# A change to a kernel

A Trainium2 kernel in raw Bass. Each change is traced through the code before it is run; then its result is given, and at the end why.

## The inputs

From the reference program:

~~~python
kernel_name = 'mk_gnn_preln_d4_gnn_r8_b7fc9b'
~~~

The reference program's inputs, by name, type and shape:

~~~text
x: float32 [384, 1024]
src: int32 [6144]
dst: int32 [6144]
edge_type_5: int32 [6144]
edge_weight: float32 [6144]
L0_gnn_edge_type_weights: float32 [4]
L0_gnn_wq: float32 [1024, 1024]
L0_gnn_bq: float32 [1024]
L0_gnn_wk: float32 [1024, 1024]
L0_gnn_bk: float32 [1024]
L0_gnn_wv: float32 [1024, 1024]
L0_gnn_bv: float32 [1024]
L0_gnn_wiq: float32 [1024, 1024]
L0_gnn_biq: float32 [1024]
L0_gnn_wik: float32 [1024, 1024]
L0_gnn_bik: float32 [1024]
L0_gnn_wiv: float32 [1024, 1024]
L0_gnn_biv: float32 [1024]
L0_gnn_wo: float32 [1024, 1024]
L0_gnn_bo: float32 [1024]
L1_gnn_W1: float32 [1024, 1500]
L1_gnn_b1: float32 [1500]
L1_gnn_W2: float32 [1500, 1024]
L1_gnn_b2: float32 [1024]
L2_gnn_W_self0: float32 [1024, 1024]
L2_gnn_W_neigh0: float32 [1024, 1024]
L2_gnn_b0: float32 [1024]
L2_gnn_W_self1: float32 [1024, 1024]
L2_gnn_W_neigh1: float32 [1024, 1024]
L2_gnn_b1: float32 [1024]
L3_gnn_bias: float32 [1024]
~~~

## The kernel

This version passes the check below. Parts that the changes do not touch are left out, as marked.

~~~python
from contextlib import ExitStack
import concourse.bass as bass
from concourse import mybir
ALU = mybir.AluOpType
ACT = mybir.ActivationFunctionType
F32 = mybir.dt.float32
F32R = mybir.dt.float32r
I32 = mybir.dt.int32
BF16 = mybir.dt.bfloat16
F16 = mybir.dt.float16
P = 128
BANK = 512
# ... lines 13 to 18 left out
def gnn_stack(nc, x, src, dst, etype, eweight, etw, wq, bq, wk, bk, wv, bv, wiq, biq, wik, bik, wiv, biv,
              wo, bo, w1, b1, w2, b2, wself0, wneigh0, sb0, wself1, wneigh1, sb1, b3, out):
    N, F = x.shape
    NT, KT = N // P, F // P
    E = src.shape[0]
    G = E // P
    MID = w1.shape[1]
    MT = -(-MID // P)
# ... lines 27 to 31 left out
    SLOTS = 4
    AHEAD = 3
    assert G * GROUP_BITS + LOWEST < 254 and E % P == 0 and N == NT * P and D == 64 and KT == 8
    with ExitStack() as ctx:
# ... lines 36 to 39 left out
        x_sb = sb("x_sb", [P, NT, F])
# ... lines 41 to 45 left out
        raw = sb("raw", [P, SLOTS, F])
        ring_hi, ring_lo = (sb(f"ring_{n}", [P, SLOTS, F], F32R) for n in ("hi", "lo"))
# ... lines 48 to 59 left out
        ident = sb("ident", [P, P])
        later = sb("later", [P, P])
        ones = sb("ones", [P, P], F32R)
        ROWS = dict(q=0, iq=8, k=16, ik=24, v=32, iv=40, mid=48, s0=48 + MT)
        NB = ROWS["s0"] + KT
        bias_rows = sb("bias_rows", [NB, P])
# ... lines 66 to 74 left out
        rstd = sb("rstd", [P, NT])
        nshift = sb("nshift", [P, NT])
# ... lines 77 to 82 left out
        ps = ctx.enter_context(nc.psum_tensor("ps", [P, 8, BANK], F32))
        tmp_n = tmp[:, :].rearrange("p (t f) -> p t f", t=NT)
# ... lines 85 to 89 left out
        c_n = [c_act[:, j * NT * F:(j + 1) * NT * F].rearrange("p (t f) -> p t f", t=NT) for j in range(2)]
        q2 = [c_act[:, j * NT * F:(j + 1) * NT * F].rearrange("p (k n) -> p k n", n=N) for j in range(2)]
        k2 = [d_act[:, j * NT * F:(j + 1) * NT * F].rearrange("p (k n) -> p k n", n=N) for j in range(2)]
        m_t = [t[:, 0:MT * N].rearrange("p (k n) -> p k n", n=N) for t in (c_act, d_act)]
        stage_i = mask[0:G, :, :].rearrange("p t n -> p (t n)").bitcast(I32)
        stage = wedge[0:G, :, :].rearrange("p t n -> p (t n)")
        prob_tiles = [tmp[:, j * NT * N:(j + 1) * NT * N] for j in range(2)] + [
            hot[:, :, :, :].rearrange("p s j n -> p (s j n)")[:, 0:2 * NT * N].bitcast(F32)]
        FILL_TILES = [[b[:, j * N:(j + 1) * N] for b in bufs for j in range(n)] + [spare[:, 0:N], spare[:, N:2 * N]]
                      for bufs, n in (((d_act,), 2 * KT), ((a_hi, a_lo), KT))]
        mask_i = mask[:, :, :].bitcast(I32)
        keyeq = wedge[:, 2, 0:P]
# ... lines 102 to 107 stand in the diff
            return buf[0:LASTM if u == U_S0 - 1 else P, u % SLOTS, :]
        def prob(h, t, c=slice(0, N)):
            return prob_tiles[h % AHEAD][:, t * N + c.start:t * N + c.stop]
        def stat(buf, h, t=None):
            c = h % AHEAD * NT
            return buf[:, c:c + NT] if t is None else buf[:, c + t:c + t + 1]
        def wait_normed(eng, n, t):
            if t < NORM_ACT[n]:
# ... lines 116 to 127 stand in the diff
        CONSTS = 10
        PARTS = [(t, slice(c, c + BANK)) for c in range(0, F, BANK) for t in range(NT)]
        PAIR = 2 * P
        PAIRS = KT // 2
        TURN_BANKS = ((6, 7, 5), (5, 3, 7))
        NORM_ACT = (2, 1, 2, NT)
        FILL = 6
        G2 = G - 2 * FILL
        assert G % SLOTS == 0 and G2 % SLOTS == 0
        GU = BANK // P
        U_DUPS = G // GU
        BITS, COUNTS, WEIGHTS = (6, 7, 0), (1, 2, 3), (4, 5, 6)
        assert U_DUPS * GU == G and U_DUPS + 2 <= 2 * KT
        TURNED = [wq, wiq, wk, wik, wv, wiv, wo]
        U_W1 = len(TURNED) * KT
        U_W2 = U_W1 + MT
# ... lines 144 to 147 left out
        assert all(u % SLOTS == 0 for u in (U_W1, U_W2, U_S0, U_N1, U_S1, U_END))
        x_in = [sem(f"x_in{t}") for t in range(NT)]
        ids_in = sem("ids_in")
        bias_in = sem("bias_in")
# ... lines 152 to 154 left out
        landed = [sem(f"landed{s}") for s in range(SLOTS)]
        consts = sem("consts")
        turned_up = sem("turned_up")
        w_hi = sem("w_hi")
        w_lo = sem("w_lo")
        w_used = sem("w_used")
# ... lines 161 to 223 left out
        m_hi = sem("m_hi")
        m_lo = sem("m_lo")
        z_up = sem("z_up")
        z_hi = sem("z_hi")
        z_lo = sem("z_lo")
        s_up = sem("s_up")
        s_added = sem("s_added")
        h_up = sem("h_up")
        f_up = sem("f_up")
        block = ctx.enter_context(nc.Block())
        @block.sync
        def _(sp_):
# ... lines 236 to 256 stand in the diff
            def free_raw(u):
                if isinstance(u, int) and u >= U_W1 + SLOTS:
                    eng.wait_ge(w_hi, u - 3)
                    eng.wait_ge(w_lo, u - 3)
                else:
# ... lines 262 to 273 stand in the diff
                free_raw(u)
                eng.dma_start(raw[:, s, :].rearrange("p (k c) -> p k c", c=P)[:, :, 0:width],
                              w[:, o * P:o * P + width].rearrange("(k p) c -> p k c", p=P)).then_inc(landed[s], 16)
            def load_rows(w, k, u):
                s = u % SLOTS
                rows = min(P, w.shape[0] - k * P)
                free_raw(u)
                eng.dma_start(raw[0:rows, s, :], w[k * P:k * P + rows, :]).then_inc(landed[s], 16)
            for o in range(MT):
                load_cols(w1, o, U_W1 + o)
            for k in range(MT):
                load_rows(w2, k, U_W2 + k)
# ... lines 286 to 299 left out
            for t in range(NT):
                eng.wait_ge(xb_ready, 3 * NT + 2 * t + 2)
                eng.dma_start(out[t * P:(t + 1) * P, N:F], x_sb[:, t, N:F]).then_inc(out_done, 16)
            for t in range(NT):
                eng.wait_ge(x4_ready, t + 1)
                eng.dma_start(out[t * P:(t + 1) * P, 0:N], x_sb[:, t, 0:N]).then_inc(out_done, 16)
            eng.wait_ge(out_done, 2 * 16 * NT)
        @block.gpsimd
        def _(eng):
            eng.memset(bias_rows[:, :], 0.0).then_inc(consts, 1)
            eng.iota(iota_i[:, 0:P], pattern=[[1, P]], base=0, channel_multiplier=-1).then_inc(consts, 1)
            eng.wait_ge(consts, 2)
            eng.tensor_scalar(ident[:, :], iota_i[:, 0:P], 0.0, None, ALU.is_equal).then_inc(consts, 1)
# ... lines 313 to 327 left out
            def fill_rows(chunk):
                for j in range(FILL):
# ... lines 330 to 332 left out
                    eng.tensor_scalar(rows[1], iota[:, :], idx[:, 0, g:g + 1], as32(wt_hi[:, g:g + 1]),
# ... lines 334 to 336 left out
            def add_row(n):
                eng.wait_ge(brow_in, 16 * (n + 1))
                for t in range(NT):
                    wait_normed(eng, n, t)
                    eng.tensor_tensor(x_sb[:, t, :], x_sb[:, t, :], brow, ALU.add).then_inc(xb_ready, 1)
# ... lines 342 to 345 left out
            eng.tensor_tensor(sp[:, 1, :], sp[:, 3, :], sp[:, 1, :], ALU.subtract).then_inc(soft_step, 1)
# ... lines 347 to 377 left out
            for t in range(NT):
                d = adj[:, t, t * P:(t + 1) * P]
                eng.tensor_tensor(d, as32(d), ident[:, :], ALU.add).then_inc(adj_ready, 1)
# ... lines 381 to 383 left out
            eng.wait_ge(w_used, U_W2)
            fill_rows(1)
            eng.wait_ge(h_up, HALF * NT)
            for t in range(NT):
                d = adj[:, t, t * P:(t + 1) * P]
                eng.tensor_tensor(d, as32(d), ident[:, :], ALU.subtract).then_inc(adj_ready, 1)
            add_row(2)
            eng.wait_ge(brow_in, 16 * 4)
            for t in range(NT):
                wait_normed(eng, 3, t)
                for c in (slice(0, N), slice(N, F)):
                    eng.tensor_tensor(x_sb[:, t, c], x_sb[:, t, c], brow[:, c], ALU.add).then_inc(xb_ready, 1)
        @block.scalar
        def _(eng):
            def hi_of_unit(u, s, slot_free=True):
# ... lines 399 to 412 stand in the diff
                    eng.activation(rstd[:, t:t + 1], mv[:, t, 1:2], ACT.Sqrt).then_inc(std_up, 1)
                root(0)
                for t in range(NT):
                    if t + 1 < NT:
# ... lines 417 to 423 stand in the diff
                    wait_normed(eng, n, t)
                    eng.activation(dst[0][:, t, c], tmp_n[:, t, c], ACT.Relu).then_inc(n_hi, 1)
            def turn_hi(n, tiles, dst):
                banks = TURN_BANKS[n // KT]
                for k in range(tiles):
                    eng.wait_ge(t_up, n + k + 1)
                    b = banks[k % 3]
                    eng.activation(dst[0][:, k:k + 1, :], ps[:, b:b + 1, 0:N], ACT.Relu).then_inc(t_hi, 1)
            norms(0)
            hi_of_unit(0, 0)
            turn_hi(0, KT, a_t)
            hi_of_unit(1, 1)
            eng.wait_ge(turned_small, 1)
            eng.activation(bias[:, :], ps[:, 7, 0:NB], ACT.Copy).then_inc(small_read, 1)
            eng.wait_ge(turned_small, 2)
            eng.activation(idx[:, :, :], ps[:, 6, 0:5 * G].rearrange("p (a g) -> p a g", a=5), ACT.Copy)\
               .then_inc(small_read, 1)
            eng.wait_ge(small_read, 1)
            def weigh(n, s):
                g1 = bass.ds(n, 1)
                if s % 2 == 0:
                    eng.activation(hot_wl[:, s, :], hot[:, s, 2, :], ACT.Copy, scale=wt_lo[:, g1])
                eng.activation(hot_wh[:, s, :], hot[:, s, 2, :], ACT.Copy, scale=as32(wt_hi[:, g1])).then_inc(weighed, 1)
            def edges_out():
# ... lines 448 to 450 left out
                with eng.Fori(1, G2 // SLOTS) as i:
# ... lines 452 to 456 left out
                eng.activation(wedge[:, 1, :], ps[:, WEIGHTS[1], 0:N], ACT.Copy).then_inc(wedge_ready, 1)
# ... lines 458 to 461 left out
            def softplus_steps():
                eng.wait_ge(soft_step, 1)
                eng.activation(sp[:, 1, :], sp[:, 1, :], ACT.Exp, scale=-1.0).then_inc(soft_step, 1)
                eng.wait_ge(soft_step, 2)
                eng.activation(sp[:, 2, :], sp[:, 1, :], ACT.Ln, bias=1.0).then_inc(soft_step, 1)
            def turned_out(L, u, o, s):
                eng.wait_ge(w_used, u + 1)
                src_ = ps[:, 4 + s % 2:5 + s % 2, 0:N]
                row = bass.ds(o + BIAS_COL[L], 1)
                eng.activation(LAYER_OUT[L][0][:, bass.ds(o, 1), :], src_, ACT.Identity,
                               bias=bias[:, row]).then_inc(acc_hi, 1)
            def v_out_hi(i, t):
                if t < NT - 1:
                    eng.wait_ge(v_up, i * (NT - 1) + t + 1)
                else:
                    eng.wait_ge(w_used, 5 * KT + 2 * i + 2)
                eng.activation(v_n[0][:, t, i * PAIR:(i + 1) * PAIR], pair_out(i, t), ACT.Copy).then_inc(v_hi, 1)
# ... lines 479 to 483 left out
            def probs_hi(h, par):
                for j in range(NT):
                    eng.wait_ge(pt_up, h * NT + j + 1)
                    eng.activation(b_t[0][:, par * NT + j, :], ps[:, 3 + j, 0:N], ACT.Copy).then_inc(pt_hi, 1)
            def heads_hi(h, pair, par):
                r = slice(D * par, D * par + D)
                eng.wait_ge(pv_up, h + 1)
                b = ROWS["iv"] + pair
                eng.activation(q2[0][r, bass.ds(pair, 1), :], ps[r, 6 + par:7 + par, 0:N],
                               ACT.Identity, bias=bias[r, b:b + 1]).then_inc(o_hi, 1)
            for L in range(len(TURNED)):
                if L == 6:
                    for h in range(H):
                        if h:
                            heads_hi(h - 1, (h - 1) // 2, (h - 1) % 2)
                        if h + 1 < H:
                            probs_hi(h + 1, (h + 1) % 2)
                        if h + AHEAD < H:
                            exps(h + AHEAD)
                    heads_hi(H - 1, (H - 1) // 2, (H - 1) % 2)
                if L == 2:
                    edges_out()
# ... lines 506 to 512 stand in the diff
                            turned_out(L, i * SLOTS + (L * KT + s), i * SLOTS + s, s)
                else:
                    for i in range(PAIRS):
                        for j in range(2):
                            hi_of_unit(L * KT + 2 * i + 2 + j, (2 * i + 2 + j) % SLOTS)
                        if L == 5:
                            for t in range(NT):
                                v_out_hi(i, t)
                                if i == PAIRS - 1:
                                    if t == NT - 1:
                                        probs_hi(0, 0)
                                    exps(t)
            def relu_tile(n, o, u, dst, rows=P):
                eng.wait_ge(w_used, u + 1)
                if n >= SLOTS:
                    eng.wait_ge(m_lo, n - SLOTS + 1)
                b = ROWS["mid"] + o if n < MT else ROWS["s0"] + o
# ... lines 530 to 532 left out
                eng.activation(dst[0][0:rows, o, :], t, ACT.Copy).then_inc(m_hi, 1)
            def aggregated_hi(n, dst):
                for k in range(KT):
                    eng.wait_ge(g_m, n + k + 1)
                    eng.activation(dst[0][:, k, :], tmp_t[:, k, :], ACT.Copy).then_inc(g_hi, 1)
# ... lines 538 to 540 left out
            for o in range(MT):
                relu_tile(o, o, U_W1 + o, m_t, P if o < MT - 1 else LASTM)
                hi_of_unit(U_W1 + o + 2, (o + 2) % SLOTS)
            for k in range(MT):
                hi_of_unit(U_W2 + k + 2, (k + 2) % SLOTS)
            def rows_hi(n, u_last, dst, scaled):
                for half in range(HALF):
                    for t in range(NT):
                        if half * NT + t < HALF * NT - 1:
                            eng.wait_ge(z_up, n + half * NT + t + 1)
                        else:
                            eng.wait_ge(w_used, u_last + 1)
                        d = dst[0][:, t, half * BANK:(half + 1) * BANK]
                        q = ps[:, 2 * t + half, :]
                        scale = col_isd[:, t:t + 1] if scaled else 1.0
                        eng.activation(d, q, ACT.Copy, scale=scale).then_inc(z_hi, 1)
# ... lines 557 to 561 left out
            for o in range(KT):
                hi_of_unit(U_S0 + 2 * o + 2, (2 * o + 2) % SLOTS)
                relu_tile(MT + o, o, U_S0 + 2 * o + 1, k2)
                hi_of_unit(U_S0 + 2 * o + 3, (2 * o + 3) % SLOTS)
            eng.wait_ge(wedge_added, 2 * NT)
            for k in range(NT):
                eng.activation(b_t[0][:, k, :], wedge[:, k, :], ACT.Copy).then_inc(wedge_hi, 1)
            for k in range(KT):
                hi_of_unit(U_N1 + k + 2, (k + 2) % SLOTS)
            rows_hi(HALF * NT - 1, U_S1 - 1, c_n, False)
            for k in range(KT - 2):
                hi_of_unit(U_S1 + k + 2, (k + 2) % SLOTS)
            for t in range(NT):
                n = 3 * NT + t
                eng.wait_ge(var_up, n + 1)
                eng.activation(rstd[:, t:t + 1], mv[:, t, 1:2], ACT.Sqrt).then_inc(std_up, 1)
                eng.wait_ge(coef_up, n + 1)
                eng.activation(tmp_n[:, t, 0:N], x_sb[:, t, 0:N], ACT.Identity, scale=rstd[:, t:t + 1],
                               bias=nshift[:, t:t + 1]).then_inc(normed_act, 1)
                eng.wait_ge(t_up, 2 * KT + t + 1)
                eng.activation(a_t[0][:, 0:NT, t * P:(t + 1) * P], last_turn(t), ACT.Relu).then_inc(t_hi, 1)
        @block.vector
        def _(eng):
            steps = [0]
            def link(ins):
# ... lines 587 to 601 stand in the diff
                eng.wait_ge(stats_up, seen)
                link(eng.bn_aggr(mv[:, t, :], stats[:, t, 0:parts, :].rearrange("p a b -> p (a b)")))
                eng.tensor_scalar(mv[:, t, 1:2], mv[:, t, 1:2], EPS, None, ALU.add).then_inc(var_up, 1)
            def coefs(n, t, by=None):
                eng.wait_ge(std_up, n * NT + t + 1)
                r = rstd[:, t:t + 1]
                link(eng.reciprocal(r, r))
                if by is not None:
                    link(eng.tensor_tensor(r, r, by[:, t:t + 1], ALU.mult))
                eng.tensor_scalar(nshift[:, t:t + 1], mv[:, t, 0:1], r, -1.0, ALU.mult, ALU.mult).then_inc(coef_up, 1)
# ... lines 612 to 618 stand in the diff
                    eng.wait_ge(n_hi, (n - 1) * len(PARTS) + j + 1)
                    eng.scalar_tensor_tensor(dst[1][:, t, c], tmp_n[:, t, c], 0.0, as32(dst[0][:, t, c]), ALU.max,
                                             ALU.subtract).then_inc(n_lo, 1)
            def turn_lo(n, tiles, dst):
                banks = TURN_BANKS[n // KT]
                for k in range(tiles):
                    eng.wait_ge(t_hi, n + k + 1)
                    eng.scalar_tensor_tensor(dst[1][:, k, :], ps[:, banks[k % 3], 0:N], 0.0, as32(dst[0][:, k, :]),
                                             ALU.max, ALU.subtract).then_inc(t_lo, 1)
            for t in range(NT):
                eng.wait_ge(x_in[t], 16)
                for half in range(HALF):
                    part_stats(t, half)
                variance(t, (t + 1) * HALF)
                if t == 1:
# ... lines 634 to 642 stand in the diff
                                     ALU.mult, ALU.add).then_inc(ids_flat, 1)
            def find_dups(u):
                for g in range(GU * u, GU * (u + 1)):
                    if g:
                        eng.wait_ge(keys_read, g)
                    else:
                        eng.wait_ge(small_read, 2)
                        eng.wait_ge(consts, CONSTS)
                    if g % GU == 0:
                        eng.wait_ge(keys_up, u + 1)
                    j = g % GU
                    eng.scalar_tensor_tensor(keyeq, ps[:, 6 + u % 2, j * P:(j + 1) * P],
                                             idx[:, 4, g:g + 1], later[:, :], ALU.is_equal, ALU.mult,
                                             accum_out=dup[:, g:g + 1]).then_inc(keys_read, 1)
            def powers():
# ... lines 658 to 667 left out
                link(eng.tensor_tensor(wt_lo[:, :], idx[:, 3, :], as32(wt_hi[:, :]), ALU.subtract))
            def hot_rows1(g, s):
                g1 = bass.ds(g, 1)
# ... lines 671 to 675 left out
            def hot_rows2(g, s):
                g1 = bass.ds(g, 1)
# ... lines 678 to 682 left out
            def edges_out():
                with eng.Fori(1, G // SLOTS) as i:
# ... lines 685 to 692 left out
                for g in range(SLOTS - 1, 3 * SLOTS):
# ... lines 694 to 697 left out
                    elif t < 2 * NT:
# ... lines 699 to 704 left out
                with eng.Fori(3, G2 // SLOTS) as i:
# ... lines 706 to 724 left out
            def turned_out(L, u, o, s):
                eng.wait_ge(acc_hi, u + 1)
                hi, lo = (LAYER_OUT[L][j][:, bass.ds(o, 1), :] for j in range(2))
                src_ = ps[:, 4 + s % 2:5 + s % 2, 0:N]
                eng.scalar_tensor_tensor(lo, src_, bias[:, bass.ds(o + BIAS_COL[L], 1)], as32(hi), ALU.add,
                                         ALU.subtract).then_inc(acc_free, 1)
# ... lines 731 to 740 left out
            def probs_lo(h, par):
                for j in range(NT):
                    eng.wait_ge(pt_hi, h * NT + j + 1)
                    eng.tensor_tensor(b_t[1][:, par * NT + j, :], ps[:, 3 + j, 0:N],
                                      as32(b_t[0][:, par * NT + j, :]), ALU.subtract).then_inc(pt_lo, 1)
            def heads_lo(h, pair, par):
                r = slice(D * par, D * par + D)
                eng.wait_ge(o_hi, h + 1)
                b = ROWS["iv"] + pair
                eng.scalar_tensor_tensor(q2[1][r, bass.ds(pair, 1), :], ps[r, 6 + par:7 + par, 0:N],
                                         bias[r, b:b + 1], as32(q2[0][r, bass.ds(pair, 1), :]), ALU.add,
                                         ALU.subtract).then_inc(o_lo, 1)
            for L in range(len(TURNED)):
                if L == 2:
                    edges_out()
                if L == 3:
                    degrees()
                if L == 6:
                    row_sums(1)
                    probs_lo(0, 0)
                    for h in range(H):
                        if h + 2 < H:
                            row_sums(h + 2)
                        if h + AHEAD < H:
                            mask_scores(h + AHEAD)
                        if h:
                            heads_lo(h - 1, (h - 1) // 2, (h - 1) % 2)
                        if h + 1 < H:
                            probs_lo(h + 1, (h + 1) % 2)
                    heads_lo(H - 1, (H - 1) // 2, (H - 1) % 2)
# ... lines 771 to 776 stand in the diff
                            find_dups(u)
                        elif u == U_DUPS:
                            powers()
                        elif u == U_DUPS + 1:
                            for s in range(SLOTS):
                                hot_rows1(s, s)
# ... lines 783 to 794 stand in the diff
                                eng.wait_ge(v_hi, i * NT + t + 1)
                                eng.tensor_tensor(v_n[1][:, t, c], pair_out(i, t), as32(v_n[0][:, t, c]),
                                                  ALU.subtract).then_inc(v_lo, 1)
                                if i == PAIRS - 1:
                                    if t == 0:
                                        eng.wait_ge(mask_ready, NT)
                                    mask_scores(t)
                                    if t == 1:
                                        row_sums(0)
                            else:
                                if t < NT - 1:
                                    eng.wait_ge(y_up, i * (NT - 1) + t + 1)
                                else:
                                    eng.wait_ge(w_used, L * KT + 2 * i + 2)
                                if i == 0 and t == 0:
                                    eng.wait_ge(xb_ready, NT)
                                eng.tensor_tensor(x_sb[:, t, c], pair_out(i, t), x_sb[:, t, c],
# ... lines 812 to 825 left out
            def aggregated_lo(n, row, dst):
                eng.wait_ge(n_lo, (n // KT + 1) * len(PARTS))
                for k in range(KT + 1):
                    if k < KT:
                        eng.wait_ge(g_up, n + k + 1)
                        eng.tensor_tensor(tmp_t[:, k, :], ps[:, 6 + k % 2, 0:N], row[:, :], ALU.mult).then_inc(g_m, 1)
                    if k:
                        eng.wait_ge(g_hi, n + k)
                        eng.tensor_tensor(dst[1][:, k - 1, :], tmp_t[:, k - 1, :], as32(dst[0][:, k - 1, :]),
                                          ALU.subtract).then_inc(g_lo, 1)
            def relu_lo(n, o, dst, rows=P):
                eng.wait_ge(m_hi, n + 1)
                eng.tensor_tensor(dst[1][0:rows, o, :], tmp_t[0:rows, n % SLOTS, :], as32(dst[0][0:rows, o, :]),
                                  ALU.subtract).then_inc(m_lo, 1)
# ... lines 840 to 842 left out
            for o in range(MT):
                relu_lo(o, o, m_t, P if o < MT - 1 else LASTM)
                lo_of_unit(U_W1 + o + 2, (o + 2) % SLOTS)
            for k in range(MT):
                lo_of_unit(U_W2 + k + 2, (k + 2) % SLOTS)
            def rows_lo(n, dst, scaled):
                for half in range(HALF):
                    for t in range(NT):
# ... lines 851 to 854 left out
                        if scaled:
                            last = eng.scalar_tensor_tensor(lo, q, col_isd[:, t:t + 1], as32(hi), ALU.mult,
                                                            ALU.subtract)
                        else:
                            last = eng.tensor_tensor(lo, q, as32(hi), ALU.subtract)
                        last.then_inc(z_lo, 1)
            def add_aggregated(b, blocks, half, t, col, ready):
                eng.wait_ge(h_up, blocks + b + 1)
                xs = x_sb[:, t, half * BANK:(half + 1) * BANK]
# ... lines 864 to 883 left out
            for o in range(KT):
                lo_of_unit(U_S0 + 2 * o + 2, (2 * o + 2) % SLOTS)
                relu_lo(MT + o, o, k2)
                lo_of_unit(U_S0 + 2 * o + 3, (2 * o + 3) % SLOTS)
            eng.wait_ge(wedge_hi, NT)
            for k in range(NT):
                eng.tensor_tensor(b_t[1][:, k, :], wedge[:, k, :], as32(b_t[0][:, k, :]),
                                  ALU.subtract).then_inc(wedge_lo, 1)
            for k in range(KT):
                lo_of_unit(U_N1 + k + 2, (k + 2) % SLOTS)
            rows_lo(HALF * NT, c_n, False)
            for k in range(KT - 2):
                lo_of_unit(U_S1 + k + 2, (k + 2) % SLOTS)
            eng.wait_ge(xb_ready, 3 * NT)
            for half in range(HALF):
                for t in range(NT):
                    if half * NT + t < HALF * NT - 1:
                        eng.wait_ge(s_up, half * NT + t + 1)
                    else:
                        eng.wait_ge(w_used, U_END)
                    xs = x_sb[:, t, half * BANK:(half + 1) * BANK]
                    eng.tensor_tensor(xs, ps[:, 2 * t + half, :], xs, ALU.add).then_inc(s_added, 1)
            eng.wait_ge(s_added, HALF * NT)
            def last_lo(t):
                eng.wait_ge(t_hi, 2 * KT + t + 1)
                cols = slice(t * P, (t + 1) * P)
                eng.scalar_tensor_tensor(a_t[1][:, 0:NT, cols], last_turn(t), 0.0, as32(a_t[0][:, 0:NT, cols]),
                                         ALU.max, ALU.subtract).then_inc(t_lo, 1)
            def last_add(t):
                eng.wait_ge(xb_ready, 3 * NT + 2 * t + 1)
                eng.wait_ge(f_up, t + 1)
                eng.tensor_tensor(x_sb[:, t, 0:N], ps[:, t, 0:N], x_sb[:, t, 0:N], ALU.add).then_inc(x4_ready, 1)
# ... lines 916 to 921 left out
                    if half == 0 and t:
                        coefs(3, t - 1)
                variance(t, NT * (2 * HALF + PAIRS) + b + 1)
            coefs(3, NT - 1)
            last_lo(1)
            last_lo(2)
            for t in range(NT):
                last_add(t)
        @block.tensor
        def _(eng):
            def mm3(out_, l, r, first, last):
# ... lines 933 to 947 stand in the diff
                    if k >= 3:
                        eng.wait_ge(t_lo, n + k - 2)
                    for t in range(NT):
                        if k == 0:
                            wait_normed(eng, norm, t)
                        tr = eng.transpose(ps[:, banks[k % 3], t * P:(t + 1) * P], tmp_n[:, t, k * P:(k + 1) * P],
                                           ident[:, :])
                    tr.then_inc(t_up, 1)
            turn(0, KT, 0)
            def small():
                eng.wait_ge(bias_in, 16 * 9)
                eng.transpose(ps[:, 7, 0:NB], bias_rows[:, :], ident[0:NB, 0:NB]).then_inc(turned_small, 1)
                eng.wait_ge(ids_flat, 1)
                for j in range(5):
                    tr = eng.transpose(ps[:, 6, j * G:(j + 1) * G], stage[:, j * P:(j + 1) * P], ident[0:G, 0:G])
                tr.then_inc(turned_small, 1)
                eng.wait_ge(small_read, 2)
            def keys(u):
# ... lines 966 to 969 left out
                for j in range(GU):
                    g = GU * u + j
                    tr = eng.transpose(ps[:, 6 + u % 2, j * P:(j + 1) * P],
                                       idx[:, 4, g:g + 1].to_broadcast([P, P]), ident[:, :])
                tr.then_inc(keys_up, 1)
# ... lines 975 to 990 left out
            def edges_in():
                eng.wait_ge(w_lo, 2 * KT + 2)
                for base, groups, edge_pass in ((0, G, edge_pass1), (G, G2, edge_pass2)):
# ... lines 994 to 997 left out
                    with eng.Fori(1, groups // SLOTS - 1) as i:
                        for s in range(SLOTS):
                            edge_pass(i * SLOTS + (base + s), s, False, False)
                    for s in range(SLOTS):
                        edge_pass(base + groups - SLOTS + s, s, False, s == SLOTS - 1)
                eng.wait_ge(adj_raw, NT)
                eng.wait_ge(bits_read, NT)
                for s in range(NT):
                    eng.matmul(ps[:, 7, 0:N], ones[:, :], adj[:, s, :], start=s == 0, stop=s == NT - 1)
                for t in range(NT):
                    for s in range(NT):
                        mm = eng.matmul(ps[:, 7, N + 2 * t:N + 2 * t + 2], adj[:, s, t * P:(t + 1) * P], ones[:, 0:2],
                                        start=s == 0, stop=s == NT - 1)
                mm.then_inc(deg_up, 1)
# ... lines 1012 to 1025 stand in the diff
                    if x_split:
                        eng.wait_ge(t_lo, k + 1)
                    mm = mm3(ps[:, 4 + s % 2, 0:N], ring(s, k), [b[:, k, :] for b in LAYER_IN[L]], k == 0, k == KT - 1)
                mm.then_inc(w_used, 1)
            def scores(h):
                r = slice(D * (h % 2), D * (h % 2) + D)
                for t in range(NT):
                    if h >= 1:
                        eng.wait_ge(sc_read, (h - 1) * NT + t + 1)
                    mm3(ps[:, t, 0:N], [q[r, h // 2, t * P:(t + 1) * P] for q in q2], [k[r, h // 2, :] for k in k2],
                        True, True).then_inc(sc_up, 1)
            def turn_probs(h):
                for j in range(NT):
                    if h >= 1:
                        eng.wait_ge(pt_lo, (h - 1) * NT + j + 1)
                    for t in range(NT):
                        if j == 0:
                            eng.wait_ge(p_ready, h * NT + t + 1)
                        tr = eng.transpose(ps[:, 3 + j, t * P:(t + 1) * P], prob(h, t, slice(j * P, (j + 1) * P)),
                                           ident[:, :])
                    tr.then_inc(pt_up, 1)
            def attend(h, par):
                if h >= 2:
                    eng.wait_ge(o_lo, h - 1)
                for j in range(NT):
                    eng.wait_ge(pt_lo, h * NT + j + 1)
                    mm = mm3(ps[:, 6 + par, 0:N], [v[:, j, (h // 2) * P:(h // 2 + 1) * P] for v in v_n],
                             [q[:, par * NT + j, :] for q in b_t], j == 0, j == NT - 1)
                mm.then_inc(pv_up, 1)
# ... lines 1055 to 1063 stand in the diff
                    else:
                        eng.wait_ge(o_lo, H)
                s = u % SLOTS
                for t in range(NT):
                    if i * NT + t >= 4:
                        eng.wait_ge(v_lo if L == 5 else x1_ready, i * NT + t - 3)
                    for k in range(KT):
                        mm = mm3(pair_out(i, t), [b[:, k, t * P:(t + 1) * P] for b in LAYER_IN[L]],
                                 [b[:, s:s + 2, k * P:(k + 1) * P] for b in (ring_hi, ring_lo)], k == 0, k == KT - 1)
                    if t < NT - 1:
                        mm.then_inc(v_up if L == 5 else y_up, 1)
                    else:
                        mm.then_inc(w_used, 2)
                    if L == 5 and i == PAIRS - 1:
                        if t == 0:
                            eng.wait_ge(w_lo, u + 4)
                        scores(t)
            for L in range(len(TURNED)):
                if L == 2:
                    edges_in()
# ... lines 1084 to 1097 stand in the diff
                if L == 5:
                    eng.wait_ge(v_lo, PAIRS * NT)
                    turn_probs(0)
                    for h in range(H):
                        if h + AHEAD < H:
                            scores(h + AHEAD)
                        if h + 1 < H:
                            turn_probs(h + 1)
                        attend(h, h % 2)
            def aggregate(n, act, parts):
                for k in range(KT):
                    if k % (KT // HALF) == 0:
# ... lines 1110 to 1117 left out
            def relu_unit(n, u, act, first, last, m=P, counts=None):
                s = u % SLOTS
                eng.wait_ge(w_lo, u + 1)
                if first and n >= 2:
                    eng.wait_ge(m_r, n - 1)
                for k in range(KT):
                    if counts is not None:
# ... lines 1125 to 1127 left out
                mm.then_inc(w_used, 1)
            def rows_layer(act, u0, tiles, lastrows, ready, up, bank_free):
                for k in range(tiles):
                    u = u0 + k
                    r = P if k < tiles - 1 else lastrows
                    eng.wait_ge(w_lo, u + 1)
                    eng.wait_ge(m_lo, ready + k + 1)
                    for half in range(HALF):
                        for t in range(NT):
                            if k == 0:
                                bank_free(half * NT + t)
                            mm = mm3(ps[:, 2 * t + half, :], [a[0:r, k, t * P:(t + 1) * P] for a in act],
                                     [b[0:r, u % SLOTS, half * BANK:(half + 1) * BANK] for b in (ring_hi, ring_lo)],
                                     k == 0, k == tiles - 1)
                            if half * NT + t == HALF * NT - 1:
                                mm.then_inc(w_used, 1)
                            elif k == tiles - 1:
# ... lines 1145 to 1165 left out
            for o in range(MT):
                relu_unit(o, U_W1 + o, a_t, True, True, P if o < MT - 1 else LASTM,
# ... lines 1168 to 1191 left out
            def turn_last(t):
                wait_normed(eng, 3, t)
                for k in range(NT):
                    tr = eng.transpose(ps[:, NT + t, k * P:(k + 1) * P], tmp_n[:, t, k * P:(k + 1) * P], ident[:, :])
                tr.then_inc(t_up, 1)
# ... lines 1197 to 1227 left out
~~~

## The check

Each version is built for the chip and then run in the instruction-level simulator with its race detector on. The run must end, and the outputs must be finite and agree with the reference within bounds. A version can fail by a data race, a semaphore race, a deadlock, NaN or inf, wrong values, a read of memory that it has not written, or a refusal by the build. The simulator fills memory that was never written with NaN and refuses most reads of bytes that still belong to an earlier tile. The race detector takes semaphore waits and drains, with what follows from them, as order. Queue order serves between TensorE's matmuls and transposes, except in the row-tile case below; on another engine it does not order a compute instruction's write after an earlier compute instruction's read, whatever the distance. It also counts as data races, when nothing orders them, two engines on one PSUM bank and 32-partition quadrant, reads included; two matmuls from different row tiles of one tiling mode into one bank and quadrant; and two Pool instructions in which different Q7 cores both read or both write the same 16 partitions, the cores being counted from each operand's start partition. A wait on an engine's compute instruction covers its earlier compute instructions. Most reads of SBUF or PSUM bytes last written under another tensor's name are refused, padding included.

## Change 1, to the kernel above

~~~diff
--- before.py
+++ after.py
@@ -102,6 +102,13 @@
         code = [wedge[:, 2, P + j * G:P + (j + 1) * G] for j in range(2)]
         hot_dst, hot_wh, hot_wl = k2[0][:, 0:SLOTS, :], k2[0][:, SLOTS:2 * SLOTS, :], k2[1][:, 0:SLOTS, :]
         brow = mask[:, :, :].rearrange("p t n -> p (t n)")[:, 0:F]
+        QUADS = 4
+        QW = P // QUADS
+        spread = [True] * 6 + [False]
+        def flipped(s):
+            return ps[:, 2 * (s % 2):2 * (s % 2) + 2, :].rearrange("p h c -> p (h c)")
+        def fan(v):
+            return v.rearrange("(a k r) -> k a r", a=QUADS, r=QW)
         def unit_part(u, buf):
             if u == U_W2 - 1:
                 return buf[:, u % SLOTS, :].rearrange("p (k c) -> p k c", c=P)[:, :, 0:LASTM]
@@ -116,12 +123,18 @@
                 eng.wait_ge(normed_act, sum(NORM_ACT[:n]) + t + 1)
             else:
                 eng.wait_ge(normed_dve, n * NT - sum(NORM_ACT[:n + 1]) + t + 1)
+        def normed(n, t):
+            return tmp_n[:, t, :].rearrange("p (k a r) -> p a k r", a=QUADS, r=QW) if n == 0 else tmp_n[:, t, :]
+        def x_cols(n, t):
+            return x_sb[:, t, :].rearrange("p (a k r) -> p a k r", a=QUADS, r=QW) if n == 0 else x_sb[:, t, :]
         def pair_out(i, t):
             return ps[:, 4 + (i * NT + t) % 4, 0:PAIR]
         def last_turn(t):
             return ps[:, NT + t, 0:N].rearrange("p (k n) -> p k n", n=P)
         def as32(ap):
             return ap.bitcast(F32)
+        def landings(u):
+            return 16 * (QUADS * U_W1 // SLOTS + (u - U_W1) // SLOTS + 1)
         LAYER_IN = [a_t, b_t, a_t, b_t, a_t, b_t, q2]
         LAYER_OUT = [b_t, q2, b_t, k2, b_t]
         BIAS_COL = [ROWS[r] for r in ("q", "iq", "k", "ik", "v")]
@@ -236,21 +249,38 @@
             eng = sp_
             for t in range(NT):
                 eng.dma_start(x_sb[:, t, :], x[t * P:(t + 1) * P, :]).then_inc(x_in[t], 16)
+            def load_turned(L, o, s):
+                w = TURNED[L]
+                out_rows = w.rearrange("(b o c) i -> o c b i", b=QUADS, c=QW) if L in (0, 2, 4) \
+                    else w.rearrange("(o b c) i -> o c b i", b=QUADS, c=QW)
+                combed = w.rearrange("(o c b) (k a r) -> o a c (b k) r", c=QW, b=QUADS, a=QUADS, r=QW)
+                for a in range(QUADS):
+                    part_ = slice(a * QW, (a + 1) * QW)
+                    if spread[L]:
+                        eng.dma_start(raw[part_, s, :].rearrange("p (b i) -> p b i", b=QUADS),
+                                      out_rows[o, :, :, a * 2 * P:(a + 1) * 2 * P]).then_inc(landed[s], 16)
+                    else:
+                        eng.dma_start(raw[part_, s, :].rearrange("p (j r) -> p j r", r=QW),
+                                      combed[o, a]).then_inc(landed[s], 16)
             for s in range(2):
-                eng.dma_start(raw[:, s, :], TURNED[0][s * P:(s + 1) * P, :]).then_inc(landed[s], 16)
+                load_turned(0, s, s)
             for j, v in enumerate((src, dst, etype)):
                 eng.dma_start(stage_i[:, j * P:(j + 1) * P], v.rearrange("(g p) -> g p", p=P)).then_inc(ids_in, 16)
             eng.dma_start(stage[:, 3 * P:4 * P], eweight.rearrange("(g p) -> g p", p=P)).then_inc(ids_in, 16)
             eng.wait_ge(consts, 1)
             for name, v in (("q", bq), ("iq", biq), ("k", bk), ("ik", bik), ("v", bv), ("iv", biv), ("s0", sb0)):
-                eng.dma_start(bias_rows[ROWS[name]:ROWS[name] + KT, :], v.rearrange("(k p) -> k p", p=P)).then_inc(bias_in, 16)
+                row = bias_rows[ROWS[name]:ROWS[name] + KT, :]
+                if name in ("q", "k", "v"):
+                    eng.dma_start(row.rearrange("k (a r) -> k a r", a=QUADS), fan(v)).then_inc(bias_in, 16)
+                else:
+                    eng.dma_start(row, v.rearrange("(k p) -> k p", p=P)).then_inc(bias_in, 16)
             full = (MT - 1) * P
             eng.dma_start(bias_rows[ROWS["mid"]:ROWS["mid"] + MT - 1, :],
                           b1[0:full].rearrange("(k p) -> k p", p=P)).then_inc(bias_in, 16)
             r = ROWS["mid"] + MT - 1
             eng.dma_start(bias_rows[r:r + 1, 0:LASTM], b1[full:MID].rearrange("(a n) -> a n", a=1)).then_inc(bias_in, 16)
             for s in range(2, SLOTS):
-                eng.dma_start(raw[:, s, :], TURNED[0][s * P:(s + 1) * P, :]).then_inc(landed[s], 16)
+                load_turned(0, s, s)
             eng.dma_start(sp[:, 0, :], etw.partition_broadcast(P)).then_inc(etw_in, 16)
             eng.wait_ge(ids_flat, 1)
             eng.dma_start(brow, bo.partition_broadcast(P)).then_inc(brow_in, 16)
@@ -262,12 +292,11 @@
                     eng.wait_ge(turned_up, u - 3)
             for s in range(SLOTS):
                 free_raw(SLOTS + s)
-                eng.dma_start(raw[:, s, :], TURNED[0][(SLOTS + s) * P:(SLOTS + s + 1) * P, :]).then_inc(landed[s], 16)
+                load_turned(0, SLOTS + s, s)
             for L in range(1, len(TURNED)):
-                with eng.Fori(0, KT // SLOTS) as i:
-                    for s in range(SLOTS):
-                        eng.wait_ge(turned_up, i * SLOTS + (L * KT + s - 3))
-                        eng.dma_start(raw[:, s, :], TURNED[L][bass.ds(i * (SLOTS * P) + s * P, P), :]).then_inc(landed[s], 16)
+                for o in range(KT):
+                    free_raw(L * KT + o)
+                    load_turned(L, o, o % SLOTS)
             def load_cols(w, o, u):
                 s = u % SLOTS
                 width = min(P, w.shape[1] - o * P)
@@ -399,14 +428,14 @@
                 if isinstance(u, int) and u >= U_W1:
                     if slot_free:
                         eng.wait_ge(w_used, u - 3)
-                    eng.wait_ge(landed[s], 16 * (u // SLOTS + 1))
+                    eng.wait_ge(landed[s], landings(u))
                     d, r = unit_part(u, ring_hi), unit_part(u, raw)
                     eng.activation(d, r, ACT.Copy).then_inc(w_hi, 1)
                 else:
+                    if not isinstance(u, int) or u >= SLOTS:
+                        eng.wait_ge(w_used, u - 3)
                     eng.wait_ge(turned_up, u + 1)
-                    tp = 2 * (s % 2)
-                    eng.activation(ring_hi[:, s, :], ps[:, tp:tp + 2, :].rearrange("p b c -> p (b c)"),
-                                   ACT.Copy).then_inc(w_hi, 1)
+                    eng.activation(ring_hi[:, s, :], flipped(s), ACT.Copy).then_inc(w_hi, 1)
             def norms(n):
                 def root(t):
                     eng.wait_ge(var_up, n * NT + t + 1)
@@ -417,7 +446,7 @@
                         root(t + 1)
                     if t < NORM_ACT[n]:
                         eng.wait_ge(coef_up, n * NT + t + 1)
-                        eng.activation(tmp_n[:, t, :], x_sb[:, t, :], ACT.Identity, scale=rstd[:, t:t + 1],
+                        eng.activation(normed(n, t), x_cols(n, t), ACT.Identity, scale=rstd[:, t:t + 1],
                                        bias=nshift[:, t:t + 1]).then_inc(normed_act, 1)
             def norms_hi(n, dst):
                 for t, c in PARTS:
@@ -506,7 +535,11 @@
                     softplus_steps()
                 if L == 4:
                     isd_roots()
-                if L < 5:
+                if L == 0:
+                    for o in range(KT):
+                        hi_of_unit(o + 2, (o + 2) % SLOTS)
+                        turned_out(L, o, o, o % SLOTS)
+                elif L < 5:
                     with eng.Fori(0, KT // SLOTS) as i:
                         for s in range(SLOTS):
                             hi_of_unit(i * SLOTS + (L * KT + s + 2), (s + 2) % SLOTS)
@@ -587,15 +620,21 @@
                 steps[0] += 1
                 ins.then_inc(dve_step, 1)
                 eng.wait_ge(dve_step, steps[0])
+            def flip(u, s, landed_value, plain=True):
+                if not isinstance(u, int) or u >= 2:
+                    eng.wait_ge(w_lo, u - 1)
+                eng.wait_ge(landed[s], landed_value)
+                to = flipped(s).rearrange("p (k b c) -> p k b c", b=QUADS, c=QW) if plain else                     flipped(s).rearrange("p (k c b) -> p k b c", b=QUADS, c=QW)
+                eng.transpose(to,
+                              raw[:, s, :].rearrange("p (b k r) -> p k b r", b=QUADS, r=QW)).then_inc(turned_up, 1)
             def lo_of_unit(u, s):
                 eng.wait_ge(w_hi, u + 1)
                 if isinstance(u, int) and u >= U_W1:
                     d, r, h = (unit_part(u, b) for b in (ring_lo, raw, ring_hi))
                     eng.tensor_tensor(d, r, as32(h), ALU.subtract).then_inc(w_lo, 1)
                 else:
-                    tp = 2 * (s % 2)
-                    eng.tensor_tensor(ring_lo[:, s, :], ps[:, tp:tp + 2, :].rearrange("p b c -> p (b c)"),
-                                      as32(ring_hi[:, s, :]), ALU.subtract).then_inc(w_lo, 1)
+                    eng.tensor_tensor(ring_lo[:, s, :], flipped(s), as32(ring_hi[:, s, :]),
+                                      ALU.subtract).then_inc(w_lo, 1)
             def part_stats(t, part, width=BANK):
                 eng.bn_stats(stats[:, t, part, :], x_sb[:, t, part * width:(part + 1) * width]).then_inc(stats_up, 1)
             def variance(t, seen, parts=HALF):
@@ -612,7 +651,7 @@
             def norm_tile(n, t, by=None):
                 coefs(n, t, by)
                 eng.wait_ge(coef_up, n * NT + t + 1)
-                eng.tensor_scalar(tmp_n[:, t, :], x_sb[:, t, :], rstd[:, t:t + 1], nshift[:, t:t + 1],
+                eng.tensor_scalar(normed(n, t), x_cols(n, t), rstd[:, t:t + 1], nshift[:, t:t + 1],
                                   ALU.mult, ALU.add).then_inc(normed_dve, 1)
             def norms_lo(n, dst):
                 for j, (t, c) in enumerate(PARTS):
@@ -634,9 +673,12 @@
                     coefs(0, 0)
             coefs(0, 1)
             norm_tile(0, 2)
+            flip(0, 0, 16 * QUADS)
             lo_of_unit(0, 0)
+            flip(1, 1, 16 * QUADS)
             turn_lo(0, KT, a_t)
             lo_of_unit(1, 1)
+            flip(2, 2, 16 * QUADS)
             eng.wait_ge(ids_in, 16 * 4)
             link(eng.tensor_copy(stage[:, 0:3 * P], stage_i[:, 0:3 * P]))
             eng.scalar_tensor_tensor(stage[:, 4 * P:5 * P], stage[:, 0:P], float(N), stage[:, P:2 * P],
@@ -771,6 +813,7 @@
                 if L < 2:
                     for o in range(KT):
                         u = L * KT + o
+                        flip(u + 3, (u + 3) % SLOTS, 16 * QUADS * ((u + 3) // SLOTS + 1))
                         lo_of_unit(u + 2, (u + 2) % SLOTS)
                         turned_out(L, u, o, o % SLOTS)
                         if u < U_DUPS:
@@ -783,12 +826,17 @@
                 elif L < 5:
                     with eng.Fori(0, KT // SLOTS) as i:
                         for s in range(SLOTS):
+                            v = L * KT + s + 3
+                            flip(i * SLOTS + v, v % SLOTS, i * (16 * QUADS) + 16 * QUADS * (v // SLOTS + 1))
                             lo_of_unit(i * SLOTS + (L * KT + s + 2), (s + 2) % SLOTS)
                             turned_out(L, i * SLOTS + (L * KT + s), i * SLOTS + s, s)
                 else:
                     for i in range(PAIRS):
                         for j in range(2):
-                            lo_of_unit(L * KT + 2 * i + 2 + j, (2 * i + 2 + j) % SLOTS)
+                            v = L * KT + 2 * i + 2 + j
+                            if v + 1 < U_W1:
+                                flip(v + 1, (v + 1) % SLOTS, 16 * QUADS * ((v + 1) // SLOTS + 1), v + 1 < 6 * KT)
+                            lo_of_unit(v, v % SLOTS)
                         for t in range(NT):
                             c = slice(i * PAIR, (i + 1) * PAIR)
                             if L == 5:
@@ -933,15 +981,7 @@
                 eng.matmul(out_, l[0], r[0], start=first, stop=False)
                 eng.matmul(out_, l[1], r[0], start=False, stop=False)
                 return eng.matmul(out_, l[0], r[1], start=False, stop=last)
-            def turn_unit(landed_value, s):
-                eng.wait_ge(landed[s], landed_value)
-                for k in range(KT):
-                    tr = eng.transpose(ps[:, 2 * (s % 2) + k // 4, (k % 4) * P:(k % 4 + 1) * P],
-                                       raw[:, s, k * P:(k + 1) * P], ident[:, :])
-                tr.then_inc(turned_up, 1)
             eng.wait_ge(consts, 3)
-            turn_unit(16, 0)
-            turn_unit(16, 1)
             def turn(n, tiles, norm):
                 banks = TURN_BANKS[n // KT]
                 for k in range(tiles):
@@ -1012,14 +1052,12 @@
                 eng.wait_ge(wedge_ready, NT)
             def ring(s, k, m=P):
                 return [b[:, s, k * P:k * P + m] for b in (ring_hi, ring_lo)]
-            def turned_unit(L, u, s, landed_value, bank_free=True, x_split=False):
+            def turned_unit(L, u, s, bank_free=True, x_split=False):
                 eng.wait_ge(w_lo, u + 1)
                 if bank_free:
                     eng.wait_ge(acc_free, u - 1)
                 if L in (1, 3, 5):
                     eng.wait_ge(acc_free, L * KT - 1)
-                if landed_value is not None:
-                    turn_unit(landed_value, (s + 2) % SLOTS)
                 for k in range(KT):
                     if k == KT - 1 and L in (1, 3, 5):
                         eng.wait_ge(acc_free, L * KT)
@@ -1055,9 +1093,6 @@
             def pair(L, i):
                 u = L * KT + 2 * i
                 eng.wait_ge(w_lo, u + 2)
-                for v in (u + 2, u + 3):
-                    if v < U_W1:
-                        turn_unit(16 * (v // SLOTS + 1), v % SLOTS)
                 if i == 0:
                     if L == 5:
                         eng.wait_ge(acc_free, L * KT)
@@ -1084,14 +1119,13 @@
                 if L < 2:
                     for o in range(KT):
                         u = L * KT + o
-                        turned_unit(L, u, u % SLOTS, 16 * ((u + 2) // SLOTS + 1), u >= 2, u == 0)
+                        turned_unit(L, u, u % SLOTS, u >= 2, u == 0)
                         if u < U_DUPS:
                             keys(u)
                 elif L < 5:
                     with eng.Fori(0, KT // SLOTS) as i:
                         for s in range(SLOTS):
-                            v = L * KT + s + 2
-                            turned_unit(L, i * SLOTS + (L * KT + s), s, i * 16 + 16 * (v // SLOTS + 1))
+                            turned_unit(L, i * SLOTS + (L * KT + s), s)
                 else:
                     for i in range(PAIRS):
                         pair(L, i)
~~~

### Trace

1. The diff in order.
 - Helpers `QUADS=4`, `QW=32`, `spread`, `flipped(s)` (PSUM banks 0,1 for even s, 2,3 for odd s) and `fan`.
 - `normed`, `x_cols`: permuted view for norm 0. `landings(u)`: new `landed` values.
 - Sync: `load_turned`, four DMAs of 32 partitions per unit; q, k, v bias rows fanned; the later layers' loads unrolled.
 - Scalar: `hi_of_unit` gains a `w_used` wait and reads `flipped(s)`; L == 0 unrolled; norm 0 uses the views.
 - Vector: new `flip` transposes `raw` into `flipped(s)` and raises `turned_up`; it is called three units ahead.
 - Tensor: `turn_unit` removed from the start, from `turned_unit` and from `pair`.

2. Is the layout right for L = 0..5? `out_rows` puts w[row(b,c), a*256+k*32+r] at raw[a*32+c, b*256+k*32+r]. The 32x32 block transpose puts it at flipped[a*32+r, k*128+b*32+c]. Partition a*32+r of tile k must therefore hold feature a*256+k*32+r. `normed` writes tmp_n column k*128+a*32+r from x column a*256+k*32+r, so a_t agrees. For L = 0, 2, 4 the output rows are b*256+o*32+c, the same permutation for b_t, and `fan` permutes those biases alike. For L = 1, 3, 5 the outputs are o*128+b*32+c, natural. The layouts match.

3. L = 6: `combed` puts w[o*128+4c+b, k*128+a*32+r] at raw[a*32+c, b*256+k*32+r]. Merging (b k) needs stride b = 8*128 = 1024 = F, which holds. With `plain` false the result lands at column k*128+4c+b, natural on both sides. The flag `v + 1 < 6 * KT` switches at unit 48, as `spread` does.

4. Operands of `flip`: fp32, SBUF in, PSUM out, which the VectorE may write at 4 bytes. Each view has three free dims. The output spans two banks; the Trainium skill does not say that a VectorE write must stay within one. No refusal can be read from the lines.

5. Semaphore counts. Each unit adds 4*16 = 64 to its slot. flip(0) waits 64; flip(4) waits 64*2 = 128; L = 2, i = 1, s = 0 flips unit 23 in slot 3, waiting 64+64*(19//4+1) = 384 = 64*6, and unit 23 is the sixth in slot 3. `landings(56)` = 16*(56+0+1), after 14 units of 64 = 896, plus 16: right. Each flip's wait asks for the full sum of everything then issued on that slot, since the next load waits `turned_up >= u - 3`, which follows the flip. No partial count can pass.

6. Removed waits: does `turned_up` still protect things? flip(u) waits `w_lo >= u - 1`, so unit u-2 in the same banks has been read by the Vector engine, and by ACT through `w_hi`. The ring slot was formerly protected through the tensor queue; now `w_used >= u - 3` gives it. In L = 5, i = 1, hi(44) needs w_used 41 and pair 0 brings it to 42. At the start flip(3) needs w_lo 2, done by lo(1). flip(4) needs the DMA of unit 4, which needs turned_up 1 and ids_flat, raised before the loop. No cycle is found.

7. Who else uses banks 0-3 while a flipped unit waits there? Formerly the transposes stood in the TensorE queue, so they could not run ahead of other TensorE work. In L = 5 the tensor engine runs, in `pair` at i = 3 (u = 46), `eng.wait_ge(w_lo, u + 4)`, that is w_lo >= 50, then `scores(t)`, writing `ps[:, t, 0:N]`: banks 0, 1, 2.
 The Vector loop at i = 3: j = 0 gives v = 48, flip(49), lo(48); j = 1 gives v = 49, flip(50, 2, ...), lo(49). Unit 50 is slot 2, so `flipped(2)` is banks 0,1. w_lo reaches 50 at lo(49), after flip(50) is issued and with unit 50 unread.

8. Does a line read unit 50 before the scores? ACT's loop at L = 5 ends at hi(49). hi(50) is called at L = 6, i = 0, after all `probs_hi`, `heads_hi` and `exps` in the `L == 6` block. lo(50) also follows the attention loop in the Vector's L = 6. The old code turned unit 50 in `pair(6, 0)`, after the attention. Now `scores(0)` and `scores(1)`, and those of every later head, overwrite columns 0:384 of banks 0 and 1. No second flip of unit 50 exists: the L = 6 loop starts with v = 50 and flips 51. So six eighths of that tile of wo become attention scores.

9. Is this a race instead? flip(50) precedes lo(49) on the Vector queue, and a wait on a compute instruction covers the engine's earlier compute instructions; `scores` waits for w_lo 50. The reader ACT comes after `o_hi` of the last head, hence after `pv_up`, `attend` and all scores on the tensor queue. The Vector's reads of the last scores precede `p_ready` of that head by data flow, and `turn_probs` waits `p_ready`. The accesses appear ordered; only the contents are wrong.

10. The same pattern occurs earlier. In L = 1, u = 15, flip(18) fills banks 0,1 before `edges_in`, which waits `w_lo >= 18`. `BITS = (6, 7, 0)` and `COUNTS = (1, 2, 3)` name banks 0 and 1 for the edge passes. hi(18) runs after `edges_out`. The edge matmuls are left out, but the constants suggest that unit 18 of wk is overwritten too. The bit sums may be very large, so a non-finite value is conceivable; `G * GROUP_BITS + LOWEST < 254` keeps the sums themselves within fp32's exponent range.

11. Other places, briefly. Across L = 2..4 the flips use banks 0-3 with accumulators in 4,5, which are disjoint. `turn(0, ...)` uses 6, 7, 5, disjoint from flips 0-2. In L = 6, flip(51) uses slot 3 (banks 2,3) after the last `heads_lo`, hence after scores and after `probs_lo` of bank 3; its contents survive.

12. Weighing. The certain fault on every schedule is the clobbered flipped unit: unit 50 from the printed lines, unit 18 from the bank constants. Both are synchronised, so no race report is expected from them. Wrong wo columns go straight into x and the output as finite numbers. NaN through the huge bit sums is the second possibility, a race in left-out lines the third. The forecast is wrong values.

Verdict before the run: it gives wrong values (chance of passing: 4 in 100).

### Result

The version produced NaN or inf.

~~~text
NonfiniteError: unnamed has 2 nonfinite elements, 0.006103515625%
~~~

## Trying a fix

Steps 7, 8 and 10 found it: `flip(50)` precedes the scores and `flip(18)` the edge passes, both in banks 0 and 1. The 2 elements at 0.0061% imply 32768, which is P * PAIR, so likely `pair_out` overflowing from the overwritten weights. Both flips belong after that use.

~~~diff
--- before.py
+++ after.py
@@ -796,4 +796,9 @@
                 if L == 2:
                     edges_out()
+                    eng.wait_ge(adj_raw, NT)
+                    eng.wait_ge(bits_read, NT)
+                    eng.wait_ge(wedge_ready, NT)
+                    v = 2 * KT + 2
+                    flip(v, v % SLOTS, 16 * QUADS * (v // SLOTS + 1))
                 if L == 3:
                     degrees()
@@ -811,8 +816,11 @@
                             probs_lo(h + 1, (h + 1) % 2)
                     heads_lo(H - 1, (H - 1) // 2, (H - 1) % 2)
+                    v = 6 * KT + 2
+                    flip(v, v % SLOTS, 16 * QUADS * (v // SLOTS + 1), False)
                 if L < 2:
                     for o in range(KT):
                         u = L * KT + o
-                        flip(u + 3, (u + 3) % SLOTS, 16 * QUADS * ((u + 3) // SLOTS + 1))
+                        if u + 3 < 2 * KT + 2:
+                            flip(u + 3, (u + 3) % SLOTS, 16 * QUADS * ((u + 3) // SLOTS + 1))
                         lo_of_unit(u + 2, (u + 2) % SLOTS)
                         turned_out(L, u, o, o % SLOTS)
@@ -835,5 +843,5 @@
                         for j in range(2):
                             v = L * KT + 2 * i + 2 + j
-                            if v + 1 < U_W1:
+                            if v + 1 < U_W1 and v + 1 != 6 * KT + 2:
                                 flip(v + 1, (v + 1) % SLOTS, 16 * QUADS * ((v + 1) // SLOTS + 1), v + 1 < 6 * KT)
                             lo_of_unit(v, v % SLOTS)
~~~

Unit 18 is now turned after `adj_raw`, `bits_read` and `wedge_ready`, the waits that `edges_in` makes, and unit 50 after the last `heads_lo`. The flips stay in unit order, so `turned_up` and the `landed` sums (320 and 832) hold. No engine needs either unit earlier, so no cycle should arise. The remaining risks are a left-out reader of bank 0 or 1 that those waits miss, and a layout or race fault that the NaN hid. A pass is likely. Chance of passing: 80 in 100.

The patched version passed the check.

The pass bears out moving both flips, though neither move was run alone, and the patched version was not run on a chip. It cures the fault: each unit is turned after the foreign writes. It gives up the three-unit lead for units 18 and 50 only. Some of the three added waits may be more order than needed. That the edge passes write banks 0 and 1 is read from `BITS` and `COUNTS`, since their matmuls are left out. The overflow in `pair_out` stays a likely reading that rests partly on those lines. No other place to mend shows.

## Why change 1 failed

The deciding rule is the code's own: a PSUM tile must be read before its banks are rewritten. Semaphores that order the accesses do not help when the order is fill, overwrite, read. Before the change the tensor queue kept that order: unit 18 was transposed in the first `turned_unit` of L = 2, after `edges_in`, and unit 50 in `pair(6, 0)`, after attention. The overwrites follow the semaphores, so a chip would compute with the same foreign data (not run).

The trace in hindsight. Steps 7 to 10 found both overwritten units, and the patched version moves exactly those. Step 12 went wrong in grading the result. Step 10 rightly called a non-finite value conceivable, but weighed against it only `G * GROUP_BITS + LOWEST < 254`, a bound on the edge sums that says nothing of their use. Unit 18 is a weight tile: its values pass through the k layers and `scores`, then stand as weights again in unit 50 and meet the attention output. Step 12 called the result "finite numbers" without multiplying along that path, and step 8 treated unit 50 alone, as ordinary scores. The exact overflow could not be computed from the printed lines, but NaN or inf deserved to rank at least level with wrong values.

To carry over. When a producer moves to another engine's queue and runs further ahead, list every other user of its PSUM banks between the new write and the unchanged read. If the foreign data may hold very large values, follow the products downstream before calling the outcome finite.
